# Moving the first recurrence tile's gate reload from the SP queue to the ACT queue, and reordering the SP prologue of the recurrence

A Trainium2 kernel in raw Bass, reviewed for correctness before it was run.

## The reference

~~~python
import numpy as np
import jax
import jax.numpy as jnp
def _softmax(x, axis=-1):
    return jax.nn.softmax(x, axis=axis)
def _gelu(x):
    return jax.nn.gelu(x, approximate=True)
def _silu(x):
    return jax.nn.silu(x)
def _sigmoid(x):
    return jax.nn.sigmoid(x)
def _layernorm(x, axis=-1, eps=1e-05):
    m = jnp.mean(x, axis=axis, keepdims=True)
    v = jnp.var(x, axis=axis, keepdims=True)
    return (x - m) / jnp.sqrt(v + eps)
def _scatter_add(tgt, idx, src, axis=0):
    return tgt.at[idx].add(src)
def _segment_sum(src, seg, n):
    return jax.ops.segment_sum(src, seg, n)
kernel_name = 'mk_cond_resid_d2_seqx_r4_64bf8c'
def setup_inputs(seed: int=0):
    np.random.seed(seed)
    _w = jnp.asarray
    def _rec_inputs():
        import jax
        import jax.numpy as jnp
        _rk = jax.random.key(seed)
        x = -0.0003929 + 0.9999 * jax.random.normal(jax.random.fold_in(_rk, 1), (16, 256, 512), jnp.float32)
        _lenS = 256 - jax.random.randint(jax.random.fold_in(_rk, 7), (16,), 0, max(1, 256 // 4) + 1, jnp.int32)
        _lenS2 = 256 - jax.random.randint(jax.random.fold_in(_rk, 8), (16,), 0, max(1, 256 // 4) + 1, jnp.int32)
        cond_2048 = 0.00782532 + 1.00527 * jax.random.normal(jax.random.fold_in(_rk, 11), (16, 512), jnp.float32)
        return (x, cond_2048)
    x, cond_2048 = _rec_inputs()
    def _L0_cond_setup():
        import jax, jax.numpy as jnp
        import numpy as np
        HEADS = 16
        EPS = 1e-06
        def _rms_norm(x, g):
            xf = x.astype(jnp.float32)
            y = xf * jax.lax.rsqrt(jnp.mean(xf * xf, axis=-1, keepdims=True) + EPS)
            return y.astype(x.dtype) * g
        key = jax.random.key(seed)
        ks = jax.random.split(key, 6)
        b, n, dim, emb_dim = (4, 512, 512, 512)
        d_head = dim // HEADS
        return {'x': jax.random.normal(ks[0], (b, n, dim), jnp.float32), 'emb': jax.random.normal(ks[1], (b, 1, emb_dim), jnp.float32), 'W_emb': jax.random.normal(ks[2], (emb_dim, 2 * dim), jnp.float32) * emb_dim ** (-0.5), 'b_emb': jnp.zeros((2 * dim,), jnp.float32), 'g_norm': jnp.ones((dim,), jnp.float32), 'W_qkv': jax.random.normal(ks[3], (dim, 3 * dim), jnp.float32) * dim ** (-0.5), 'g_q': jnp.ones((d_head,), jnp.float32), 'g_k': jnp.ones((d_head,), jnp.float32), 'W_out': jax.random.normal(ks[4], (dim, dim), jnp.float32) * dim ** (-0.5)}
    _L0_cond_all = _L0_cond_setup()
    _L0_cond_in = {k: v for k, v in _L0_cond_all.items() if k in ('W_emb', 'b_emb', 'g_norm', 'W_qkv', 'g_q', 'g_k', 'W_out')}
    del _L0_cond_all
    def _L1_cond_setup():
        import jax, jax.numpy as jnp
        import numpy as np
        B, T, D = (16, 128, 512)
        key = jax.random.key(seed)
        k0, k1, k2, k3 = jax.random.split(key, 4)
        scale = 1.0 / np.sqrt(D)
        return {'initial_state': jax.random.normal(k0, (B, D), jnp.float32), 'inputs': jax.random.normal(k1, (B, T, D), jnp.float32), 'W_ih': jax.random.normal(k2, (D, 3 * D), jnp.float32) * scale, 'W_hh': jax.random.normal(k3, (D, 3 * D), jnp.float32) * scale, 'b_ih': jnp.zeros((3 * D,), jnp.float32), 'b_hh': jnp.zeros((3 * D,), jnp.float32)}
    _L1_cond_all = _L1_cond_setup()
    _L1_cond_in = {k: v for k, v in _L1_cond_all.items() if k in ('W_ih', 'W_hh', 'b_ih', 'b_hh')}
    del _L1_cond_all
    return {'x': x, 'cond_2048': cond_2048, 'L0_cond_W_emb': _L0_cond_in['W_emb'], 'L0_cond_b_emb': _L0_cond_in['b_emb'], 'L0_cond_g_norm': _L0_cond_in['g_norm'], 'L0_cond_W_qkv': _L0_cond_in['W_qkv'], 'L0_cond_g_q': _L0_cond_in['g_q'], 'L0_cond_g_k': _L0_cond_in['g_k'], 'L0_cond_W_out': _L0_cond_in['W_out'], 'L1_cond_W_ih': _L1_cond_in['W_ih'], 'L1_cond_W_hh': _L1_cond_in['W_hh'], 'L1_cond_b_ih': _L1_cond_in['b_ih'], 'L1_cond_b_hh': _L1_cond_in['b_hh']}
def reference(x, cond_2048, L0_cond_W_emb, L0_cond_b_emb, L0_cond_g_norm, L0_cond_W_qkv, L0_cond_g_q, L0_cond_g_k, L0_cond_W_out, L1_cond_W_ih, L1_cond_W_hh, L1_cond_b_ih, L1_cond_b_hh):
    import jax
    import jax.numpy as jnp
    def _L0_cond_ref(x, emb, W_emb, b_emb, g_norm, W_qkv, g_q, g_k, W_out):
        import jax, jax.numpy as jnp
        import numpy as np
        HEADS = 16
        EPS = 1e-06
        def _rms_norm(x, g):
            xf = x.astype(jnp.float32)
            y = xf * jax.lax.rsqrt(jnp.mean(xf * xf, axis=-1, keepdims=True) + EPS)
            return y.astype(x.dtype) * g
        b, n, dim = x.shape
        h = HEADS
        d = dim // h
        scale_shift = emb @ W_emb + b_emb
        scale, shift = jnp.split(scale_shift, 2, axis=-1)
        xn = _rms_norm(x, g_norm) * (1.0 + scale) + shift
        qkv = xn @ W_qkv
        qkv = qkv.reshape(b, n, 3, h, d)
        q, k, v = jnp.moveaxis(qkv, 2, 0)
        q = jnp.swapaxes(q, 1, 2)
        k = jnp.swapaxes(k, 1, 2)
        v = jnp.swapaxes(v, 1, 2)
        q = _rms_norm(q, g_q)
        k = _rms_norm(k, g_k)
        logits = jnp.einsum('bhqd,bhkd->bhqk', q, k) * d ** (-0.5)
        attn = jax.nn.softmax(logits, axis=-1)
        o = jnp.einsum('bhqk,bhkd->bhqd', attn, v)
        o = jnp.swapaxes(o, 1, 2).reshape(b, n, dim)
        return o + o @ W_out
    def _L1_cond_ref(initial_state, inputs, W_ih, W_hh, b_ih, b_hh):
        import jax, jax.numpy as jnp
        import numpy as np
        B, T, D = (16, 128, 512)
        def cell(h, x):
            gi = x @ W_ih + b_ih
            gh = h @ W_hh + b_hh
            i_r, i_z, i_n = jnp.split(gi, 3, axis=-1)
            h_r, h_z, h_n = jnp.split(gh, 3, axis=-1)
            r = jax.nn.sigmoid(i_r + h_r)
            z = jax.nn.sigmoid(i_z + h_z)
            n = jnp.tanh(i_n + r * h_n)
            h_new = (1.0 - z) * n + z * h
            return (h_new, h_new)
        xs = jnp.swapaxes(inputs, 0, 1)
        _, hs = jax.lax.scan(cell, initial_state, xs)
        return jnp.swapaxes(hs, 0, 1)
    x = x + _L0_cond_ref(x, cond_2048[:, None, :], L0_cond_W_emb, L0_cond_b_emb, L0_cond_g_norm, L0_cond_W_qkv, L0_cond_g_q, L0_cond_g_k, L0_cond_W_out)
    x = x + _L1_cond_ref(cond_2048, x, L1_cond_W_ih, L1_cond_W_hh, L1_cond_b_ih, L1_cond_b_hh)
    return x
_drawn_inputs = setup_inputs
def setup_inputs(seed=0):
    import zlib
    import numpy as np
    out = dict(_drawn_inputs(seed))
    spreads = {'L0_cond_b_emb': (0.0, 0.1),
     'L0_cond_g_norm': (1.0, 0.2),
     'L0_cond_g_q': (1.0, 0.6),
     'L0_cond_g_k': (1.0, 0.6),
     'L1_cond_b_ih': (0.0, 0.311),
     'L1_cond_b_hh': (0.0, 0.499)}
    factors = {}
    for name, (base, spread) in spreads.items():
        noise = np.random.default_rng([zlib.crc32(name.encode()), seed]).standard_normal(out[name].shape)
        drawn = base * np.exp(spread * noise) if base else spread * noise
        out[name] = jnp.asarray(drawn.astype(out[name].dtype))
    for name, factor in factors.items():
        out[name] = (out[name] * factor).astype(out[name].dtype)
    return out
~~~

## The kernel before

This version passed the check below.

Parts that the change does not touch are left out, as marked.

~~~python
from contextlib import ExitStack
import concourse.bass as bass
from concourse import mybir
F32 = mybir.dt.float32
F32R = mybir.dt.float32r
BF16 = mybir.dt.bfloat16
ALU = mybir.AluOpType
ACT = mybir.ActivationFunctionType
AXX = mybir.AxisListType.X
NB = 16
T = 256
D = 512
NH = 16
DH = 32
KC = 4
ST = 8
NT = T // ST
NU = NB * 8
NP = NU // 2
EPS = 1e-6
ADDR = 16512
SPACE = 212832
PASS = [("project", 0, 1, 0), ("rows", 1, 0), ("rows", 1, 1)]
# ... lines 24 to 38 left out
BANK = {p: 6 if p[0] in ("project", "out") or p == ("rows", 1, 1) else 7 for p in PASS}
EMPTIED = {}
# ... lines 41 to 44 left out
GP = 2 * KC
FIRST = 12
PIECES = 3 * GP * (NT - 1) - FIRST
START = [min(3 * _t, PIECES) for _t in range(T + 1)]
# ... lines 49 to 54 left out
def cond_resid_kernel(nc, x, cond, W_emb, b_emb, g_norm, W_qkv, g_q, g_k, W_out, W_ih, W_hh, b_ih, b_hh, out):
    gscr = nc.dram_tensor("gscr", [NT, 128, 4, 3, 128], F32, kind="Internal").ap()
    xscr = nc.dram_tensor("xscr", [T, NB, D], F32, kind="Internal").ap()
    xblk = nc.dram_tensor("xblk", [T, NB, D], F32, kind="Internal").ap()
    with ExitStack() as ctx:
        arena = ctx.enter_context(nc.sbuf_tensor("arena", [128, SPACE // 4], F32))
# ... lines 61 to 91 left out
        P = sb("P", [128, 4, 4, T])
# ... lines 93 to 113 left out
        V = sb("V", [128, 2, 2, D])
# ... lines 115 to 117 left out
        PT = sb("PT", [128, 2, 4, 2, 128])
# ... lines 119 to 123 left out
        wstage = sb("wstage", [128, KC, 3 * D])
        cnat = sb("cnat", [NB, D])
        vnat = sb("vnat", [14, 128])
        condT = sb("condT", [128, KC, 32])
        E2 = sb("E2", [128, 2, NB])
        E = sb("E", [128, NB])
        assert base[0] <= a_qk
        base[0] = a_oh
        bhh = sb("bhh", [128, 3 * D])
        base[0] = a_wl
        wout = sb("wout", [128, KC, D])
        base[0] = a_w
        whh = sb("whh", [128, KC, 3 * D])
        GI0 = sb("GI0", [128, ST, 5, 128])
        x1n0 = sb("x1n0", [128, D])
        BN = sb("BN", [128, 128])
        assert base[0] <= a_wi
        base[0] = a_qk
        GI1 = sb("GI1", [128, ST, 5, 128])
        x1T = sb("x1T", [128, 2, 4, KC, 32])
        nat0 = sb("nat0", [128, 3, D])
        assert base[0] <= a_xb
        base[0] = a_wo
        nat1 = sb("nat1", [128, 3, D])
        assert base[0] <= a_wo + 16384
        nat = [nat0, nat1]
        GI = [GI0, GI1]
        base[0] = a_V
        outG = sb("outG", [128, 2, ST, 128])
        assert base[0] <= a_sq
        base[0] = a_P
        v_rz, v_v, v_w, v_n, v_c, v_h = (sb(f"v{k}", [128, 2, 128 if k == 0 else 64]) for k in range(6))
        base[0] = a_sq
        hG = sb("hG", [128, 2, 128])
        hT = sb("hT", [128, 128])
        x1n1 = sb("x1n1", [128, D])
        x1n = [x1n0, x1n1]
        assert base[0] <= a_P
        ps = ctx.enter_context(nc.psum_tensor("ps", [128, 8, 512], F32))
        pS = [ps[:, 0:4, T * e:T * e + T] for e in range(2)]
        pP = ps[:, 4:6, :].rearrange("p a (j k t) -> p (a j) k t", j=2, k=2)
        pO, pR = ps[:, 5, 0:256], ps[:, 7, 0:256]
        pM = ps[:, 7, :]
        F = [ps[:, 6, :], ps[:, 2, :], ps[:, 3, :]]
        pss = ps[:, 6, 0:2 * KC * NB].rearrange("p (m b) -> p m b", b=NB)
        whg = whh.rearrange("p c (g n) -> p c g n", g=3)
        def sem(name):
            return ctx.enter_context(nc.semaphore(name))
        s_x, s_lcd, s_lc, s_lwo, s_bl = (sem(n) for n in ("x", "cond", "consts", "wout", "biases"))
        s_xr = [sem("xres0"), sem("xres1")]
        s_lwe = [sem(f"wemb{c}") for c in range(KC)]
        s_lw = {g: sem(f"wqkv{g}") for g in range(3)}
        s_id, s_cT, s_cTs, s_vn, s_vT, s_cp, s_cd, s_ca, s_ss, s_aff, s_ws, s_wsd, s_woh, s_wi, s_bias = (
            sem(n) for n in ("ident", "cond_turned", "cond_kept", "consts_turned", "consts_kept", "cond_proj", "cond_low", "cond_high", "ss", "aff", "wq_high",
                             "wq_low", "wo_high", "wo_low", "bias_sum"))
        s_ssx, s_rx, s_xs, s_xT, s_xn, s_xh, s_xlo, s_xl0 = (
            sem(n) for n in ("x_squares", "x_rsqrt", "x_scaled", "x_turned", "x_affine", "x_high", "x_low", "x_low_first"))
        s_qkv, s_sq, s_red, s_rq, s_nrm, s_qT, s_v = (
            sem(n) for n in ("projected", "squared", "reduced", "rsqrt", "normed", "turned", "v_kept"))
        s_S, s_mx, s_ex, s_ri, s_rb, s_P, s_pa, s_pd, s_rT, s_pv, s_o, s_oh, s_ol, s_op = (
            sem(n) for n in ("scores", "maxima", "exps", "recips", "recips_wide", "p_turned", "p_low", "p_high", "recips_turned",
                             "pv", "o", "o_high", "o_low", "out_proj"))
        s_ev = {k: sem(f"bank{k}_empty") for k in (6, 7)}
        s_qk0 = [sem("q_kept0"), sem("k_kept0")]
        s_xo = [sem("x1_out0"), sem("x1_out1")]
        s_xb = [sem("x1_blocks_out0"), sem("x1_blocks_out1")]
        s_bz, s_bb, s_b0, s_lwh, s_lwi = (sem(n) for n in ("pool_setup", "bn_load", "h0_load", "whh", "wih"))
        s_1T, s_1k, s_1c, s_g, s_gb, s_sd = (
            sem(n) for n in ("first_x1_turned", "first_x1_kept", "x1_blocks_turned", "gate", "gate_kept", "seeded"))
        s_xl, s_st, s_gl, s_out = ([sem(f"{n}{e}") for e in range(2)] for n in ("x1_load", "gate_out", "gate_in", "h_out"))
        s_sum = [sem("sum0"), sem("sum1")]
        s_tr, s_u, s_w, s_n, s_d, s_h, s_hc, s_og = (
            sem(n) for n in ("rz", "rn", "pre_n", "n", "parts_h", "h", "h_turned", "og"))
        def emptied(eng, piece):
            eng.wait_ge(s_ev[BANK[piece]], EMPTIED[piece])
        def loaded(eng, tt):
            eng.wait_ge(s_gl[tt % 2], 128 * (tt // 2 + 1) + (0 if tt % 2 else 128))
        block = ctx.enter_context(nc.Block())
        @block.sync
        def _(sp):
            x_v = xscr.rearrange("(t s) b d -> t (s b) d", s=ST)
            xb_v = xblk.rearrange("(t s) b d -> t (s b) d", s=ST)
            x_j = xscr.rearrange("(t s) b (j f) -> t j b s f", s=ST, j=4)
            def load_x(b):
                if b:
                    sp.wait_ge(s_xT, 2 * b)
                sp.dma_start(xb, x[b].rearrange("(i p) d -> p i d", p=128)).then_inc(s_x, 16)
            def load_residual(b, i):
                if b:
                    emptied(sp, ("out", b - 1, i))
                sp.dma_start(xres[i], x[b, 128 * i:128 * i + 128, :]).then_inc(s_xr[i], 16)
            def store_x1(b, i):
                emptied(sp, ("out", b, i))
                sp.dma_start(xscr[128 * i:128 * i + 128, b, :], x1s[i]).then_inc(s_xo[i], 16)
            def load_whh(j, k):
                g = (k + 2) % 3
                sp.dma_start(whh[32 * j:32 * j + 32, :, k * D:k * D + D],
                             W_hh[128 * j:128 * j + 128, g * D:g * D + D].rearrange("(c f) n -> f c n", c=KC)).then_inc(s_lwh, 16)
            def store_blocks(b, i):
                emptied(sp, ("out", b, i))
                for a in range(4):
                    sp.dma_start(xblk[128 * i:128 * i + 128, b, 128 * a:128 * a + 128].rearrange("t (c k) -> t c k", c=KC),
                                 x1s[i].rearrange("p (c a k) -> p a c k", c=KC, a=4)[:, a]).then_inc(s_xb[i], 16)
            def load_x1(tt):
                sp.wait_ge(s_xo[0], 16 * NB)
                sp.dma_start(x1n[tt % 2], x_v[tt]).then_inc(s_xl[tt % 2], 16)
            def load_blocks(tt, a):
                if a == 0:
                    sp.wait_ge(s_xb[tt // (NT // 2)], 64 * NB)
                    if tt == 2:
                        sp.wait_ge(s_1T, 1)
                    elif tt > 2:
                        sp.wait_ge(s_1c, tt - 2)
                sp.dma_start(x1n[tt % 2][32 * a:32 * a + 32, :].rearrange("p (r f) -> p r f", r=4),
                             xb_v[tt, :, 128 * a:128 * a + 128].rearrange("(r p) f -> p r f", r=4)).then_inc(s_xl[tt % 2], 16)
            def gi_free(tt):
                sp.wait_ge(s_og, ST * (tt - 1))
                sp.wait_ge(s_h, 2 * ST * (tt - 1))
            def load_gx(tt, j):
                sp.dma_start(GI[tt % 2][32 * j:32 * j + 16, :, 4, :], x_j[tt, j]).then_inc(s_gl[tt % 2], 16)
            def load_gates(tt, j):
                v = gscr[tt].rearrange("(s b) j g f -> j b s (g f)", s=ST)
                sp.wait_ge(s_st[tt % 2], 48 * (tt // 2 + 1))
                sp.dma_start(GI[tt % 2][32 * j:32 * j + 16, :, 1:4, :].rearrange("p s g f -> p s (g f)"),
                             v[j]).then_inc(s_gl[tt % 2], 16)
            def load_first_gate(g):
                sp.wait_ge(s_st[0], 16 * (g + 1))
                for j in range(4):
                    sp.dma_start(GI0[32 * j:32 * j + 16, :, 1 + g, :],
                                 gscr[0, :, j, g, :].rearrange("(s b) f -> b s f", s=ST)).then_inc(s_gl[0], 16)
            def store_gate(tt, g):
                e2 = tt % 2
                sp.wait_ge(s_gb, 3 * tt + g + 1)
                sp.dma_start(gscr[tt, :, :, g, :], nat[e2][:, g, :].rearrange("p (j f) -> p j f", j=4)).then_inc(s_st[e2], 16)
            load_x(0)
            sp.dma_start(cnat, cond).then_inc(s_lcd, 16)
            for c in range(KC):
                sp.dma_start(wemb[:, c, :], W_emb[128 * c:128 * c + 128, :]).then_inc(s_lwe[c], 16)
            sp.dma_start(vnat[0:8, :], b_emb.rearrange("(c p) -> c p", p=128)).then_inc(s_lc, 16)
            sp.dma_start(vnat[8:12, :], g_norm.rearrange("(c p) -> c p", p=128)).then_inc(s_lc, 16)
            for j in range(4):
                sp.dma_start(vnat[12:13, 32 * j:32 * j + 32], g_q.rearrange("(o p) -> o p", o=1)).then_inc(s_lc, 16)
                sp.dma_start(vnat[13:14, 32 * j:32 * j + 32], g_k.rearrange("(o p) -> o p", o=1)).then_inc(s_lc, 16)
            for g in (1, 0, 2):
                sp.dma_start(wstage[:, :, g * D:(g + 1) * D],
                             W_qkv[:, g * D:(g + 1) * D].rearrange("(c p) n -> p c n", p=128)).then_inc(s_lw[g], 16)
            load_x(1)
            sp.dma_start(wout, W_out.rearrange("(c p) n -> p c n", p=128)).then_inc(s_lwo, 16)
            sp.dma_start(bias, b_ih.rearrange("(o n) -> o n", o=1).to_broadcast([128, 3 * D])).then_inc(s_bl, 16)
            sp.dma_start(bhh, b_hh.rearrange("(o n) -> o n", o=1).to_broadcast([128, 3 * D])).then_inc(s_bl, 16)
            for b in range(NB):
                if b + 2 < NB:
                    load_x(b + 2)
                if b == 1:
                    sp.wait_ge(s_wsd, 3 * KC)
                    sp.wait_ge(s_ss, 1)
                    for g in range(3):
                        sp.dma_start(wih[:, :, g * D:(g + 1) * D],
                                     W_ih[:, g * D:(g + 1) * D].rearrange("(c p) n -> p c n", p=128)).then_inc(s_lwi, 16)
                if b == NB - 1:
                    sp.wait_ge(s_qkv, 6 * b + 4)
                    for j in range(4):
                        for k in range(2):
                            load_whh(j, k)
                if b:
                    store_x1(b - 1, 0)
                    load_residual(b, 0)
                    store_blocks(b - 1, 0)
                else:
                    load_residual(0, 0)
                    load_residual(0, 1)
                if b == NB - 1:
                    sp.wait_ge(s_qkv, 6 * NB)
                    sp.wait_ge(s_bz, 1)
                    for j in range(4):
                        sp.dma_start(BN[32 * j:32 * j + 32, :], b_hh[2 * D + 128 * j:2 * D + 128 * j + 128]
                                     .rearrange("(o n) -> o n", o=1).to_broadcast([32, 128])).then_inc(s_bb, 16)
                    for j in range(4):
                        sp.dma_start(hG[32 * j:32 * j + 16, 1, :], cond[:, 128 * j:128 * j + 128]).then_inc(s_b0, 16)
                    for j in range(4):
                        load_whh(j, 2)
                if b:
                    store_x1(b - 1, 1)
                    load_residual(b, 1)
                if b:
                    store_blocks(b - 1, 1)
            store_x1(NB - 1, 0)
            load_x1(0)
            store_blocks(NB - 1, 0)
            sp.wait_ge(s_bz, 9)
            for j in range(4):
                load_gx(0, j)
            for a in range(4):
                load_blocks(1, a)
            store_gate(0, 0)
            load_first_gate(0)
            for a in range(4):
                load_blocks(2, a)
            store_gate(0, 1)
            load_first_gate(1)
            for a in range(4):
                load_blocks(3, a)
            store_gate(0, 2)
            load_first_gate(2)
            store_x1(NB - 1, 1)
            store_gate(1, 0)
            o_v = out.rearrange("b (t s) (j f) -> t j b s f", s=ST, j=4)
            def store_h(tt, j):
                sp.wait_ge(s_og, ST * (tt + 1))
                sp.dma_start(o_v[tt, j], outG[32 * j:32 * j + 16, tt % 2, :, :]).then_inc(s_out[tt % 2], 16)
            for t in range(T):
                tt, s = t // ST, t % ST
                if t:
                    sp.wait_ge(s_og, t)
                if tt and s < 4:
                    store_h(tt - 1, s)
                if tt + 1 < NT:
                    if s == 0 and tt:
                        gi_free(tt + 1)
                    elif s == 0:
                        sp.wait_ge(s_bz, 17)
                    if s < 2:
                        load_gx(tt + 1, 2 * s)
                        load_gx(tt + 1, 2 * s + 1)
                    elif s in (5, 6):
                        load_gates(tt + 1, 2 * s - 10)
                        load_gates(tt + 1, 2 * s - 9)
                if s in (4, 7) and tt + 4 < NT:
                    a = 0 if s == 4 else 2
                    load_blocks(tt + 4, a)
                    load_blocks(tt + 4, a + 1)
                if t == 2 * ST + 4:
                    store_blocks(NB - 1, 1)
                for pt, g, k, turn in pieces(t):
                    if k == GP - 1:
                        store_gate(pt, g)
            for j in range(4):
                store_h(NT - 1, j)
            for e in range(2):
                sp.wait_ge(s_out[e], 64 * (NT // 2))
                sp.wait_ge(s_st[e], 48 * (NT // 2))
                sp.wait_ge(s_xo[e], 16 * NB)
                sp.wait_ge(s_xb[e], 64 * NB)
        @block.tensor
        def _(pe):
            def bank_free(piece):
                if EMPTIED[piece] > 1:
                    pe.wait_ge(s_ev[BANK[piece]], EMPTIED[piece] - 1)
                else:
                    pe.wait_ge(s_aff, 2)
            def x_transpose(b, half, bank):
                v = ps[:, bank, :].rearrange("p (c t) -> p c t", c=2)
                pe.wait_ge(s_xs, 2 * b + 2)
                for k in range(2):
                    for i in range(2):
                        c = 2 * half + k
                        last = pe.transpose(v[:, k, 128 * i:128 * i + 128], xb[:, i, 128 * c:128 * c + 128], ident)
                last.then_inc(s_xT, 1)
            def project(b, i, g, bank, between=None):
                pB = ps[:, bank, :]
                e2 = b % 2
                m = slice(128 * i, 128 * i + 128)
                n = slice(g * D, (g + 1) * D)
                if b:
                    pe.wait_ge(s_xlo, 2 * b + 1)
                if b:
                    terms = [(c, xp, wp) for c in range(KC) for xp, wp in ((xh, wqh), (xl, wqh), (xh, wql))]
                else:
                    terms = [(c, xp, wqh) for c in range(KC) for xp in (xh, xl)] + [(c, xh, wql) for c in range(KC)]
                for k, (c, xp, wp) in enumerate(terms):
                    if k == 9 and between:
                        between()
                    if b == 0 and xp is xl and c in (0, 2):
                        pe.wait_ge((s_xlo, s_xl0)[c // 2], 1)
                    if b == 0 and k == 0:
                        pe.wait_ge(s_xh, 1)
                        pe.wait_ge(s_ws, (2, 1, 3)[g])
                    elif b == 0 and k == 4:
                        pe.wait_ge(s_xh, 2)
                    elif b == 0 and wp is wql:
                        pe.wait_ge(s_wsd, (KC, 0, 2 * KC)[g] + c + 1)
                    last = pe.matmul(pB, xp[e2][:, c, m], wp[:, c, n], start=(k == 0), stop=(k == 3 * KC - 1))
                last.then_inc(s_qkv, 1)
            def turn(b, i, g, bank):
                r = i
                v = ps[:, bank, :].rearrange("p (c t) -> p c t", c=KC)
                pe.wait_ge(s_nrm, nth(b, i, g) + 1)
                for c in range(KC):
                    last = pe.transpose(v[:, c, :], raw[:, r, 128 * c:128 * c + 128], ident)
                last.then_inc(s_qT, 1)
            def scores(p):
                b, i, c = p // 4, p % 4 // 2, 2 * (p % 2)
                if p == 0:
                    pe.wait_ge(s_qk0[1], 2)
                    pe.wait_ge(s_qk0[0], 1)
                elif p % 4 == 0:
                    emptied(pe, ("turn", b, 1, 1))
                    emptied(pe, ("turn", b, 0, 0))
                elif p % 4 == 2:
                    emptied(pe, ("turn", b, 1, 0))
                if p:
                    pe.wait_ge(s_ex, 2 * p)
                for e in range(2):
                    for j in range(4):
                        q = slice(32 * j, 32 * j + 32)
                        last = pe.matmul(pS[e][:, j, :], qT[b % 2][q, i, c + e, :], kT[b % 2][q, :, c + e, :],
                                         start=True, stop=True)
                last.then_inc(s_S, 1)
            def turn_p(U):
                p, e = U // 2, U % 2
                if U == NU - 2:
                    pe.wait_ge(s_ex, NU)
                elif U == 0:
                    pe.wait_ge(s_v, 2)
                for j in range(4):
                    if e and j == 0:
                        pe.wait_ge(s_pa, U)
                    elif e and j == 2:
                        pe.wait_ge(s_pd, U)
                    elif p and j == 2:
                        pe.wait_ge(s_o, p)
                    for k in range(2):
                        last = pe.transpose(pP[:, j, k, :], P[:, U % 4, j, 128 * k:128 * k + 128], ident)
                    if j % 2:
                        last.then_inc(s_P, 1)
            def times_v(p):
                b, c = p // 4, 2 * (p % 2)
                pe.wait_ge(s_pa, 2 * p + 2)
                pe.wait_ge(s_pd, 2 * p + 2)
                if p % 4 == 0 and b:
                    emptied(pe, ("project", b, 0, 2))
# ... lines 455 to 549 left out
            def first_seed():
                loaded(pe, 0)
                for q in range(2):
                    pe.matmul(ps[:, q, 0:192], ident, GI0[:, 0, 0:3, 64 * q:64 * q + 64], start=True, stop=False,
                              skip_group_check=True)
            def gate_piece(tt, g, k):
                G = 3 * tt + g
# ... lines 557 to 604 left out
        def _(v):
# ... lines 606 to 687 left out
            def keep_gate(tt, g, bank):
# ... lines 689 to 692 left out
                elif tt >= 2 and g == 0:
                    v.wait_ge(s_st[e2], 48 * (tt // 2))
                v.tensor_tensor(nat[e2][:, g, :], bank, bias[:, g * D:(g + 1) * D], ALU.add).then_inc(s_gb, 1)
            v.wait_ge(s_cT, 1)
# ... lines 697 to 813 left out
            for t in range(T):
                gi = GI[t // ST % 2][:, t % ST, 3, :]
                h_old, h_new = hG[:, (t + 1) % 2, :], hG[:, t % 2, :]
                f = [slice(0, 64), slice(64, 128)]
# ... lines 818 to 859 left out
        def _(s):
# ... lines 861 to 878 left out
                bank = BANK["project", b, i, g]
                s.wait_ge(s_qkv, 2 * b + k + 1)
                s.wait_ge(s_qT, k - 1)
                s.copy(raw[:, i, :], ps[:, bank, :]).then_inc(s_ev[bank], 1)
            def square_raw(b, i, g):
                k = nth(b, i, g)
                emptied(s, ("project", b, i, g))
                s.wait_ge(s_red, k - 1)
                s.activation(sq[:, i, :], raw[:, i, :], ACT.Square).then_inc(s_sq, 1)
            def keep_turned(b, i, g):
                bank = BANK["turn", b, i, g]
                r = ps[:, bank, :].rearrange("p (c t) -> p c t", c=KC)
                s.wait_ge(s_qT, nth(b, i, g) + 1)
                if b >= 2 and i == 0:
                    s.wait_ge(s_S, 4 * (b - 1))
                if g == 0:
                    s.activation(qT[b % 2][:, i, :, :], r, ACT.Copy, scale=gqs).then_inc(s_ev[bank], 1)
                else:
                    s.copy(kT[b % 2][:, i, :, :], r).then_inc(s_ev[bank], 1)
            def keep_v(b, i):
                bank = BANK["project", b, i, 2]
                s.wait_ge(s_qkv, 6 * b + 5 + i)
                if b >= 2 and i == 0:
                    s.wait_ge(s_pv, 4 * (b - 1))
                s.copy(V[:, b % 2, i, :], ps[:, bank, :]).then_inc(s_ev[bank], 1)
            def exps(p, h):
                s.wait_ge(s_mx, 2 * p + h + 1)
                for e in range(2):
                    for j in (2 * h, 2 * h + 1):
                        last = s.activation(P[:, (2 * p + e) % 4, j, :], pS[e][:, j, :], ACT.Exp,
                                            bias=nmx[:, p % 2, j, e:e + 1], accum_out=rsum[:, p % 2, e, j:j + 1])
                last.then_inc(s_ex, 1)
            def keep_recips(p):
                s.wait_ge(s_rT, p + 1)
                if p >= 2:
                    s.wait_ge(s_ol, p - 1)
                s.copy(rTs[:, p % 2, :], pR).then_inc(s_ev[7], 1)
            def keep_turned_p(U):
                s.wait_ge(s_P, 2 * U + 1)
                if U >= 2:
                    s.wait_ge(s_pv, U // 2)
                s.copy(PT[:, U % 2, 0:2, :, :], pP[:, 0:2, :, :]).then_inc(s_pa, 1)
            def keep_first_x1(bank):
                s.wait_ge(s_1T, 1)
                s.copy(x1T[:, 0].rearrange("p r c t -> p c r t"), bank.rearrange("p (c r t) -> p c r t", c=KC, r=4)).then_inc(s_1k, 1)
            def wq_high(g):
                n = slice(g * D, (g + 1) * D)
                s.wait_ge(s_lw[g], 16)
                s.copy(wqh[:, :, n], wstage[:, :, n]).then_inc(s_ws, 1)
            def square_first(k):
                s.wait_ge(s_qkv, k + 1)
                if k == 2:
                    s.wait_ge(s_red, 1)
                s.activation(sq[:, k % 2, :], ps[:, 2 + k, :], ACT.Square).then_inc(s_sq, 1)
            square(0, 0)
            square(0, 1)
            s.wait_ge(s_cp, 2)
            s.copy(V[:, 1, 1, :], ps[:, 5, :]).then_inc(s_ca, 1)
            wq_high(1)
            x_high(0, 0)
            x_high(0, 1)
            wq_high(0)
            wq_high(2)
            square(1, 0)
            square(1, 1)
            square_first(0)
            square_first(1)
            square_first(2)
            keep_raw(0, 1, 0)
            square_raw(0, 1, 0)
            x_high(1, 0)
            s.wait_ge(s_qT, 3)
            s.activation(qT[0][:, 0, :, :], ps[:, 0, :].rearrange("p (c t) -> p c t", c=KC), ACT.Copy,
                         scale=gqs).then_inc(s_qk0[0], 1)
            exps(0, 0)
            exps(0, 1)
            x_high(1, 1)
            s.wait_ge(s_wi, KC)
            s.copy(wo_h, wout).then_inc(s_woh, 1)
            for p in range(NP):
                b, w = p // 4, p % 4
                n, m = b + 1, b + 2
                if w == 3 and m < NB:
                    x_high(m, 0)
                keep_turned_p(2 * p)
                keep_recips(p)
                if p + 1 < NP:
                    exps(p + 1, 0)
                if n < NB:
                    if w == 0:
                        keep_raw(n, 0, 1)
                        square_raw(n, 0, 1)
                    elif w == 1:
                        keep_turned(n, 0, 1)
                        keep_raw(n, 0, 0)
                        square_raw(n, 0, 0)
                    elif w == 2:
                        keep_turned(n, 0, 0)
                        keep_raw(n, 1, 0)
                        square_raw(n, 1, 0)
                    elif m < NB:
                        keep_v(n, 1)
                elif w == 0:
                    keep_v(b, 1)
                keep_turned_p(2 * p + 1)
                if p + 1 < NP:
                    exps(p + 1, 1)
                if n < NB:
                    if w == 0:
                        if b == 0:
                            keep_turned(0, 1, 0)
                        keep_raw(n, 1, 1)
                        square_raw(n, 1, 1)
                    elif w == 1:
                        keep_turned(n, 1, 1)
                    elif w == 2:
                        keep_v(n, 0)
                    else:
                        keep_turned(n, 1, 0)
                if m < NB:
                    if w < 2:
                        square(m, w)
                    elif w == 3:
                        x_high(m, 1)
            keep_first_x1(F[2])
            for t in range(T):
                def gates(q):
                    s.wait_ge(s_sum[q], t + 1)
                    s.activation(v_rz[:, q, :], ps[:, q, 64:192], ACT.Tanh, scale=0.5).then_inc(s_tr, 1)
                def one_less_z(q):
                    s.wait_ge(s_tr, 2 * t + q + 1)
                    s.activation(v_c[:, q, :], v_rz[:, q, 64:128], ACT.Copy, bias=0.5, scale=-0.5)
                def tanh_n(q):
                    s.wait_ge(s_w, 2 * t + q + 1)
                    s.activation(v_n[:, q, :], v_w[:, q, :], ACT.Tanh).then_inc(s_n, 1)
                def seed(q):
                    if t == T - 1:
                        return
                    if q == 0 and (t + 1) % ST == 0:
                        loaded(s, (t + 1) // ST)
                    s.wait_ge(s_u, 2 * t + q + 1)
                    s.copy(ps[:, q, 0:192].rearrange("p (g f) -> p g f", g=3),
                           GI[(t + 1) // ST % 2][:, (t + 1) % ST, 0:3, 64 * q:64 * q + 64]).then_inc(s_sd, 1)
                gates(0)
                one_less_z(0)
                tanh_n(0)
                gates(1)
                seed(0)
                one_less_z(1)
                tanh_n(1)
                seed(1)
        @block.gpsimd
        def _(g_):
            def rsqrt_x(b):
                g_.wait_ge(s_ssx, 2 * b + 2)
                g_.tensor_scalar(msx, ssx, 1.0 / D, EPS, ALU.mult, ALU.add).then_inc(s_rx, 1)
                g_.wait_ge(s_rx, 2 * b + 1)
                if b:
                    g_.wait_ge(s_xs, 2 * b)
                else:
                    g_.wait_ge(s_id, 4)
                g_.tensor_tensor(rx, msx, mh[:, 0:2], ALU.pow).then_inc(s_rx, 1)
            def x_low(b, half):
                h = slice(2 * half, 2 * half + 2)
                g_.wait_ge(s_xh, 2 * b + half + 1)
                g_.tensor_tensor(xl[b % 2][:, h, :], xf1 if b < 2 and half else xf, xh[b % 2][:, h, :].bitcast(F32), ALU.subtract).then_inc(s_xlo, 1)
            def rsqrt(b, i, g):
                k = nth(b, i, g)
                g_.wait_ge(s_red, k + 1)
                g_.tensor_scalar(msq[:, i, :], ssq[:, i, :], 1.0 / DH, EPS, ALU.mult, ALU.add).then_inc(s_rq, 1)
                g_.wait_ge(s_rq, 2 * k + 1)
                if k >= 2:
                    g_.wait_ge(s_nrm, k - 1)
                g_.tensor_tensor(rq[:, i, :], msq[:, i, :], mh, ALU.pow).then_inc(s_rq, 1)
            def clear(e2, k, n):
                g = GI[e2][:, k:k + n]
                g_.memset(g[:, :, 1:5, :], 0.0).then_inc(s_bz, 1)
                g_.tensor_copy(g[:, :, 0, :], BN.unsqueeze(1).to_broadcast([128, n, 128])).then_inc(s_bz, 1)
            g_.memset(ident, 0.0).then_inc(s_id, 1)
            g_.wait_ge(s_id, 1)
            g_.affine_select(out=ident, in_=ident, compare_op=ALU.not_equal, fill=1.0, base=0, pattern=[[-1, 128]],
                             channel_multiplier=1).then_inc(s_id, 1)
            g_.memset(condT, 0.0).then_inc(s_id, 1)
            g_.memset(mh, -0.5).then_inc(s_id, 1)
            rsqrt_x(0)
            x_low(0, 0)
            rsqrt_x(1)
            rsqrt(0, 0, 1)
            rsqrt(0, 1, 1)
            rsqrt(0, 0, 0)
            x_low(1, 0)
            g_.wait_ge(s_lwo, 16)
            for c in range(KC):
                w = wout[:, c, 128 * c:128 * c + 128]
                g_.tensor_tensor(w, w, ident, ALU.add).then_inc(s_wi, 1)
            x_low(1, 1)
            rsqrt(0, 1, 0)
            g_.wait_ge(s_woh, 1)
            for c in range(KC):
                g_.tensor_tensor(wo_l[:, c, :], wout[:, c, :], wo_h[:, c, :].bitcast(F32), ALU.subtract).then_inc(s_wi, 1)
            for b in range(NB - 1):
                n, m = b + 1, b + 2
                rsqrt(n, 0, 1)
                rsqrt(n, 1, 1)
                rsqrt(n, 0, 0)
                if m < NB:
                    rsqrt_x(m)
                rsqrt(n, 1, 0)
                if m < NB:
                    x_low(m, 0)
                    x_low(m, 1)
            g_.wait_ge(s_red, 4 * NB)
            g_.memset(hG, 0.0).then_inc(s_bz, 1)
            g_.wait_ge(s_qkv, 6 * NB)
            g_.wait_ge(s_bb, 64)
            for k in range(4):
                clear(0, 2 * k, 2)
            g_.wait_ge(s_S, NP)
            for k in range(4):
                clear(1, 2 * k, 2)
            for t in range(T):
                tt, k = t // ST, t % ST
                g_.wait_ge(s_h, 2 * t + 2)
                if k == 0:
                    loaded(g_, tt)
                    if tt >= 2:
                        g_.wait_ge(s_out[tt % 2], 64 * (tt // 2))
                g_.tensor_tensor(outG[:, tt % 2, k, :], hG[:, t % 2, :], GI[tt % 2][:, k, 4, :],
                                 ALU.add).then_inc(s_og, 1)
_INS = ['x', 'cond_2048', 'L0_cond_W_emb', 'L0_cond_b_emb', 'L0_cond_g_norm', 'L0_cond_W_qkv', 'L0_cond_g_q',
        'L0_cond_g_k', 'L0_cond_W_out', 'L1_cond_W_ih', 'L1_cond_W_hh', 'L1_cond_b_ih', 'L1_cond_b_hh']
_OUTS = [((16, 256, 512), 'float32')]
def kernel(**inputs):
    import numpy as _np
    import concourse.bacc as _bacc
    from concourse import mybir as _mybir
    from concourse.bass_utils import run_bass_kernel_spmd as _run
    nc = _bacc.Bacc("TRN2", target_bir_lowering=False, num_devices=1)
    arrays, args = {}, []
    for name in _INS:
        a = _np.ascontiguousarray(inputs[name])
        arrays[f"in_{name}_dram"] = a
        args.append(nc.dram_tensor(f"in_{name}_dram", a.shape, _mybir.dt.from_np(a.dtype), kind="ExternalInput").ap())
    for i, (shape, dtype) in enumerate(_OUTS):
        dt = _mybir.dt.from_np(_np.dtype(dtype))
        args.append(nc.dram_tensor(f"out_{i}_dram", shape, dt, kind="ExternalOutput").ap())
    cond_resid_kernel(nc, *args)
    r = _run(nc, [arrays], core_ids=[0])
    got = tuple(r.results[0][f"out_{i}_dram"] for i in range(len(_OUTS)))
    return got[0]
~~~

## The change

The recurrence can start only when the three input gates of tile 0 have gone out to `gscr` and come back, re-laid out, into `GI0`. The reload used to sit on the SP queue, so each gate's round trip held up the gate stores and block loads queued behind it. The reload now runs on the ACT queue, which is idle between `keep_first_x1` and the first `gates(0)`. SP sends out the tile 0 gates, the last `x1` half and the first gate of tile 1 without stopping, and loads block tile 3 afterwards.

~~~diff
--- before.py
+++ after.py
@@ -245,13 +245,8 @@
                 v = gscr[tt].rearrange("(s b) j g f -> j b s (g f)", s=ST)
                 sp.wait_ge(s_st[tt % 2], 48 * (tt // 2 + 1))
                 sp.dma_start(GI[tt % 2][32 * j:32 * j + 16, :, 1:4, :].rearrange("p s g f -> p s (g f)"),
                              v[j]).then_inc(s_gl[tt % 2], 16)
-            def load_first_gate(g):
-                sp.wait_ge(s_st[0], 16 * (g + 1))
-                for j in range(4):
-                    sp.dma_start(GI0[32 * j:32 * j + 16, :, 1 + g, :],
-                                 gscr[0, :, j, g, :].rearrange("(s b) f -> b s f", s=ST)).then_inc(s_gl[0], 16)
             def store_gate(tt, g):
                 e2 = tt % 2
                 sp.wait_ge(s_gb, 3 * tt + g + 1)
                 sp.dma_start(gscr[tt, :, :, g, :], nat[e2][:, g, :].rearrange("p (j f) -> p j f", j=4)).then_inc(s_st[e2], 16)
@@ -315,19 +310,16 @@
                 load_gx(0, j)
             for a in range(4):
                 load_blocks(1, a)
             store_gate(0, 0)
-            load_first_gate(0)
             for a in range(4):
                 load_blocks(2, a)
             store_gate(0, 1)
-            load_first_gate(1)
+            store_gate(0, 2)
+            store_x1(NB - 1, 1)
+            store_gate(1, 0)
             for a in range(4):
                 load_blocks(3, a)
-            store_gate(0, 2)
-            load_first_gate(2)
-            store_x1(NB - 1, 1)
-            store_gate(1, 0)
             o_v = out.rearrange("b (t s) (j f) -> t j b s f", s=ST, j=4)
             def store_h(tt, j):
                 sp.wait_ge(s_og, ST * (tt + 1))
                 sp.dma_start(o_v[tt, j], outG[32 * j:32 * j + 16, tt % 2, :, :]).then_inc(s_out[tt % 2], 16)
@@ -1000,8 +992,13 @@
                         square(m, w)
                     elif w == 3:
                         x_high(m, 1)
             keep_first_x1(F[2])
+            for g in range(3):
+                s.wait_ge(s_st[0], 16 * (g + 1))
+                for j in range(4):
+                    s.dma_start(GI0[32 * j:32 * j + 16, :, 1 + g, :],
+                                gscr[0, :, j, g, :].rearrange("(s b) f -> b s f", s=ST)).then_inc(s_gl[0], 16)
             for t in range(T):
                 def gates(q):
                     s.wait_ge(s_sum[q], t + 1)
                     s.activation(v_rz[:, q, :], ps[:, q, 64:192], ACT.Tanh, scale=0.5).then_inc(s_tr, 1)
~~~

## The check

The check is the build for the chip, then a run in the instruction-level simulator with its race detector on. The run must end, and the outputs must be finite and agree with the reference within bounds. The ways it can end:

A. it passes
B. a data race: two accesses to the same memory (SBUF, PSUM or DRAM) that nothing orders, a PSUM bank conflict among them
C. a semaphore race: a wait that different increments can meet, or an increment or clear that is not ordered with a wait and can change what the wait sees
D. deadlock or hang: instructions wait on each other for ever, whether the build finds the cycle, the simulator stops, or the run times out
E. NaN or inf turns up in an output or on the way
F. wrong values: finite, but they differ from the reference by more than the check allows
G. a read of memory that was never written or still holds another tile's data, or an access out of bounds
H. the build refuses the kernel: no space, an operand or instruction that the hardware rules do not allow, or a check of the builder such as low-precision accumulation
I. the chip stops the program with an error

## The review, before the run

The review goes by risk: the semaphore that now crosses queues, then memory order, deadlock, counts and layout.

**`s_st[0]`, the gate stores.** Three DMAs add 16 each: `store_gate(0, 0)`, `store_gate(0, 1)` and `store_gate(0, 2)`. The readers are the waits `s.wait_ge(s_st[0], 16 * (g + 1))`, at 16, 32 and 48.

Before the change these waits stood on SP, between the stores. SP could not issue `store_gate(0, 1)` until it had seen 16, nor `store_gate(0, 2)` until it had seen 32. Each threshold could be met by only one set of increments.

Now SP waits only on `s_gb` before a store (`sp.wait_ge(s_gb, 3 * tt + g + 1)`), which says that VectorE filled `nat`. Between stores 0 and 1 stand only the `load_blocks(2, a)` calls, which wait on `s_xb[0]` and `s_1T`. Nothing stands between stores 1 and 2 except `s_gb`. No visible line makes store 1 wait for store 0's completion or for ACT's wait.

A DMA's 16 arrives as separate increments from up to 16 engines. By the Trainium skill's "DMA: Bandwidth & Descriptors" page, completion is not FIFO per issuing engine, and two in-flight DMAs on one semaphore can fill each other's count. For example, 12 increments from store 0 and 4 from store 1 reach 16 while part of gate 0 is unwritten. ACT would then read `gscr[0, :, j, 0, :]` too early. The threshold 32 has the same fault with store 2.

The threshold 48 is sound. It needs all three stores, and the next user, `store_gate(2, 0)`, follows `keep_gate(2, 0)`, which waits for 48.

The rest of the kernel avoids this pattern. `s_lwe` has one semaphore per chunk and `s_lw` one per group. `load_gates` waits only for the full multiple of 48. VectorE's long lead between gates may hide the overlap in time, but a detector that judges ordering needs no bad timing.

**`gscr[0]`.** Written by the SP stores, read by the ACT loads; only the waits above order them. The same gap could be reported as a DRAM race.

**`GI0`.** GpSimd clears it. SP passes `sp.wait_ge(s_bz, 9)` (1 for `hG`, plus 4 × 2) before any tile 0 store. ACT's first wait follows such a store, so the clear precedes the loads. `load_gx(0, j)` writes slot 4 and the loads write slots 1 to 3, so they are disjoint.

**`s_gl[0]`.** Four `load_gx` and twelve ACT loads give 16 × 16 = 256, and `loaded(eng, 0)` asks for 128 + 128 = 256. Mixing these two queues is harmless when the wait is for the total. Tile 2's loads wait in `gi_free(2)`, after tile 0 has been consumed.

**Deadlock.** ACT has no work between `keep_first_x1` and `gates(0)`, which needs seeded sums anyway. Its wait for 48 needs SP's `store_gate(0, 2)`, which sits ahead of the tile 1 store. `load_blocks(3, a)` moves behind `store_gate(1, 0)`. Tile 3's natural place is `x1T` slot 1, which tile 1 holds until its gates finish; only 12 of those 24 pieces run before the loop. No early need for tile 3 is visible, though parts of PE and VectorE are not shown.

**Reuse.** `load_blocks(3, 0)` still waits `s_1c >= 1`, and `store_x1(NB - 1, 1)` still waits `emptied`. `nat[0]` is rewritten only after 48.

**Layout, legality, numerics.** The DMA expressions are unchanged. ACT may issue plain fp32 DMAs, and `s_st`, `s_gl`, `GI0` and `gscr` are in scope. The arithmetic is unchanged.

**Least trust:** the ACT waits for 16 and 32 on `s_st[0]` while later stores may already be adding to it.

Chances: A 0.13, B 0.07, C 0.74, D 0.03, E 0.005, F 0.01, G 0.005, H 0.01, I 0.

Forecast: C.

## The result

The version failed with a semaphore race.

~~~text
SemaphoreRace: SP (I-505) increments semaphore 179:gate_out0 from 16 to 32 and is not ordered after Activation (I-30249)'s wait for it >= 16, which can be met by SP (I-497) (incremented it to 16) and also by this update: on hardware the wait may pass after either.
~~~

## The repair

A later version passed the same check. Against the failing version:

~~~diff
--- before.py
+++ after.py
@@ -185,25 +185,32 @@
                              "pv", "o", "o_high", "o_low", "out_proj"))
         s_ev = {k: sem(f"bank{k}_empty") for k in (6, 7)}
         s_qk0 = [sem("q_kept0"), sem("k_kept0")]
         s_xo = [sem("x1_out0"), sem("x1_out1")]
         s_xb = [sem("x1_blocks_out0"), sem("x1_blocks_out1")]
         s_bz, s_bb, s_b0, s_lwh, s_lwi = (sem(n) for n in ("pool_setup", "bn_load", "h0_load", "whh", "wih"))
         s_1T, s_1k, s_1c, s_g, s_gb, s_sd = (
             sem(n) for n in ("first_x1_turned", "first_x1_kept", "x1_blocks_turned", "gate", "gate_kept", "seeded"))
         s_xl, s_st, s_gl, s_out = ([sem(f"{n}{e}") for e in range(2)] for n in ("x1_load", "gate_out", "gate_in", "h_out"))
+        s_g0 = [sem(f"first_gate_out{g}") for g in range(3)]
         s_sum = [sem("sum0"), sem("sum1")]
         s_tr, s_u, s_w, s_n, s_d, s_h, s_hc, s_og = (
             sem(n) for n in ("rz", "rn", "pre_n", "n", "parts_h", "h", "h_turned", "og"))
         def emptied(eng, piece):
             eng.wait_ge(s_ev[BANK[piece]], EMPTIED[piece])
         def loaded(eng, tt):
             eng.wait_ge(s_gl[tt % 2], 128 * (tt // 2 + 1) + (0 if tt % 2 else 128))
+        def stored(eng, tt):
+            if tt:
+                eng.wait_ge(s_st[tt % 2], 48 * ((tt + 1) // 2))
+            else:
+                for g in range(3):
+                    eng.wait_ge(s_g0[g], 16)
         block = ctx.enter_context(nc.Block())
         @block.sync
         def _(sp):
             x_v = xscr.rearrange("(t s) b d -> t (s b) d", s=ST)
             xb_v = xblk.rearrange("(t s) b d -> t (s b) d", s=ST)
             x_j = xscr.rearrange("(t s) b (j f) -> t j b s f", s=ST, j=4)
             def load_x(b):
                 if b:
                     sp.wait_ge(s_xT, 2 * b)
@@ -237,25 +244,25 @@
                 sp.dma_start(x1n[tt % 2][32 * a:32 * a + 32, :].rearrange("p (r f) -> p r f", r=4),
                              xb_v[tt, :, 128 * a:128 * a + 128].rearrange("(r p) f -> p r f", r=4)).then_inc(s_xl[tt % 2], 16)
             def gi_free(tt):
                 sp.wait_ge(s_og, ST * (tt - 1))
                 sp.wait_ge(s_h, 2 * ST * (tt - 1))
             def load_gx(tt, j):
                 sp.dma_start(GI[tt % 2][32 * j:32 * j + 16, :, 4, :], x_j[tt, j]).then_inc(s_gl[tt % 2], 16)
             def load_gates(tt, j):
                 v = gscr[tt].rearrange("(s b) j g f -> j b s (g f)", s=ST)
-                sp.wait_ge(s_st[tt % 2], 48 * (tt // 2 + 1))
+                stored(sp, tt)
                 sp.dma_start(GI[tt % 2][32 * j:32 * j + 16, :, 1:4, :].rearrange("p s g f -> p s (g f)"),
                              v[j]).then_inc(s_gl[tt % 2], 16)
             def store_gate(tt, g):
                 e2 = tt % 2
                 sp.wait_ge(s_gb, 3 * tt + g + 1)
-                sp.dma_start(gscr[tt, :, :, g, :], nat[e2][:, g, :].rearrange("p (j f) -> p j f", j=4)).then_inc(s_st[e2], 16)
+                sp.dma_start(gscr[tt, :, :, g, :], nat[e2][:, g, :].rearrange("p (j f) -> p j f", j=4)).then_inc(s_st[e2] if tt else s_g0[g], 16)
             load_x(0)
             sp.dma_start(cnat, cond).then_inc(s_lcd, 16)
             for c in range(KC):
                 sp.dma_start(wemb[:, c, :], W_emb[128 * c:128 * c + 128, :]).then_inc(s_lwe[c], 16)
             sp.dma_start(vnat[0:8, :], b_emb.rearrange("(c p) -> c p", p=128)).then_inc(s_lc, 16)
             sp.dma_start(vnat[8:12, :], g_norm.rearrange("(c p) -> c p", p=128)).then_inc(s_lc, 16)
             for j in range(4):
                 sp.dma_start(vnat[12:13, 32 * j:32 * j + 32], g_q.rearrange("(o p) -> o p", o=1)).then_inc(s_lc, 16)
                 sp.dma_start(vnat[13:14, 32 * j:32 * j + 32], g_k.rearrange("(o p) -> o p", o=1)).then_inc(s_lc, 16)
@@ -347,19 +354,19 @@
                 if t == 2 * ST + 4:
                     store_blocks(NB - 1, 1)
                 for pt, g, k, turn in pieces(t):
                     if k == GP - 1:
                         store_gate(pt, g)
             for j in range(4):
                 store_h(NT - 1, j)
             for e in range(2):
                 sp.wait_ge(s_out[e], 64 * (NT // 2))
-                sp.wait_ge(s_st[e], 48 * (NT // 2))
+                stored(sp, NT - 1 - e)
                 sp.wait_ge(s_xo[e], 16 * NB)
                 sp.wait_ge(s_xb[e], 64 * NB)
         @block.tensor
         def _(pe):
             def bank_free(piece):
                 if EMPTIED[piece] > 1:
                     pe.wait_ge(s_ev[BANK[piece]], EMPTIED[piece] - 1)
                 else:
                     pe.wait_ge(s_aff, 2)
@@ -677,19 +684,19 @@
             def turn_blocks(tt):
                 v.wait_ge(s_xl[tt % 2], 64 * (tt // 2 + 1) if tt % 2 else 16 + 64 * (tt // 2))
                 v.transpose(x1T[:, tt % 2].rearrange("p r c t -> p (r c t)"), x1n[tt % 2]).then_inc(s_1c, 1)
             def keep_gate(tt, g, bank):
                 e2 = tt % 2
                 v.wait_ge(s_g, 3 * tt + g + 1)
                 if tt == 1 and g == 0:
                     v.wait_ge(s_op, 2 * NB)
                 elif tt >= 2 and g == 0:
-                    v.wait_ge(s_st[e2], 48 * (tt // 2))
+                    stored(v, tt - 2)
                 v.tensor_tensor(nat[e2][:, g, :], bank, bias[:, g * D:(g + 1) * D], ALU.add).then_inc(s_gb, 1)
             v.wait_ge(s_cT, 1)
             v.wait_ge(s_id, 3)
             v.tensor_copy(condT[:, :, 0:NB], pM[:, 0:KC * NB].rearrange("p (c b) -> p c b", c=KC)).then_inc(s_cTs, 1)
             v.tensor_tensor(E2, ident[:, 0:64].rearrange("p (a b) -> p a b", b=32)[:, :, 0:NB],
                             ident[:, 64:128].rearrange("p (a b) -> p a b", b=32)[:, :, 0:NB], ALU.add).then_inc(s_cTs, 1)
             v.wait_ge(s_cTs, 2)
             v.tensor_tensor(E, E2[:, 0, :], E2[:, 1, :], ALU.add).then_inc(s_cTs, 1)
             x_scale(0)
@@ -988,19 +995,19 @@
                     else:
                         keep_turned(n, 1, 0)
                 if m < NB:
                     if w < 2:
                         square(m, w)
                     elif w == 3:
                         x_high(m, 1)
             keep_first_x1(F[2])
             for g in range(3):
-                s.wait_ge(s_st[0], 16 * (g + 1))
+                s.wait_ge(s_g0[g], 16)
                 for j in range(4):
                     s.dma_start(GI0[32 * j:32 * j + 16, :, 1 + g, :],
                                 gscr[0, :, j, g, :].rearrange("(s b) f -> b s f", s=ST)).then_inc(s_gl[0], 16)
             for t in range(T):
                 def gates(q):
                     s.wait_ge(s_sum[q], t + 1)
                     s.activation(v_rz[:, q, :], ps[:, q, 64:192], ACT.Tanh, scale=0.5).then_inc(s_tr, 1)
                 def one_less_z(q):
                     s.wait_ge(s_tr, 2 * t + q + 1)
~~~

## Which parts matter

Each of these was run through the same check:

- only the part of the repair at lines 194 to 194 (from `s_sum = [sem("sum0"), sem("sum1")]`) of the failing version: failed with a semaphore race, as before
- the repair without its part at lines 246 to 246 (from `sp.wait_ge(s_st[tt % 2], 48 * (tt // 2 + 1))`) of the failing version: deadlocked ("DeadlockException: Deadlock detected! / simulate(): machine quiescent with 53 timeline(s) still parked — deadlock: /   core 0 I-22446: parked on SemWait { wait: SyncWait { sync_type: semaphore, id: 193, ant_name: Some("n"), wait_mode: sem_ge_imm, wait_value: Some(32), wait_reg: None }, receive_overhead_ns: 7 }")
- the repair without its part at lines 252 to 252 (from `sp.dma_start(gscr[tt, :, :, g, :], nat[e2][:, g, :].rearrange("p (j f)`) of the failing version: deadlocked ("DeadlockException: Deadlock detected! / simulate(): machine quiescent with 25 timeline(s) still parked — deadlock: /   core 0 I-22066: parked on SemWait { wait: SyncWait { sync_type: semaphore, id: 190, ant_name: Some("rz"), wait_mode: sem_ge_imm, wait_value: Some(1), wait_reg: None }, receive_overhead_ns: 7 }")
- the repair without its part at lines 356 to 356 (from `sp.wait_ge(s_st[e], 48 * (NT // 2))`) of the failing version: deadlocked ("DeadlockException: Deadlock detected! / simulate(): machine quiescent with 5 timeline(s) still parked — deadlock: /   core 0 I-1824: parked on SemWait { wait: SyncWait { sync_type: semaphore, id: 179, ant_name: Some("gate_out0"), wait_mode: sem_ge_imm, wait_value: Some(768), wait_reg: None }, receive_overhead_ns: 0 }")
- the repair without its part at lines 686 to 997 (from `v.wait_ge(s_st[e2], 48 * (tt // 2))`) of the failing version: deadlocked ("DeadlockException: Deadlock detected! / simulate(): machine quiescent with 25 timeline(s) still parked — deadlock: /   core 0 I-22066: parked on SemWait { wait: SyncWait { sync_type: semaphore, id: 190, ant_name: Some("rz"), wait_mode: sem_ge_imm, wait_value: Some(1), wait_reg: None }, receive_overhead_ns: 7 }")

## Why

**The fault.** Tile 0's three gate stores are DMAs from SP that all count on one semaphore: `store_gate` ends in `.then_inc(s_st[e2], 16)`, and `e2` is 0. The new ACT code reads that running total at three levels, `s.wait_ge(s_st[0], 16 * (g + 1))`, that is 16, 32 and 48.

In the earlier version the same waits stood on SP, in `load_first_gate`. Its wait for 16 came before `store_gate(0, 1)` was issued, and its wait for 32 before `store_gate(0, 2)`. So no later store could be adding while an earlier level was still awaited.

The change moved the waits to ACT and left nothing in their place on SP. Between the first two stores SP now passes only the `load_blocks(2, a)` calls and `sp.wait_ge(s_gb, 3 * tt + g + 1)`. The latter says that VectorE has filled `nat`. It does not say that the previous store has landed, or that ACT has passed its wait.

**The message.** Semaphore 179 is `gate_out0`, which is `s_st[0]`. It is fed first by tile 0, so the increment to 16 (I-497) is `store_gate(0, 0)`, and the one from 16 to 32 (I-505) is `store_gate(0, 1)`. The wait for 16 (I-30249) is ACT's wait at `g = 0`. The second increment is not ordered after that wait, so the wait can be met by either update. By the same reading the wait for 32 has this fault with `store_gate(0, 2)`; the message does not reach it.

**What cures it.** Three lines work together:
- `s_g0`, one semaphore per gate of tile 0;
- the choice `s_st[e2] if tt else s_g0[g]` in `store_gate`;
- ACT's `s.wait_ge(s_g0[g], 16)`.

Each of these semaphores receives one DMA's 16, so the wait means that this gate's store has landed. This is a cure, not a silencing. Adding the semaphores alone failed with the race as before. Leaving out the `store_gate` line deadlocked, with a wait for `rz` at 1: ACT stays at its waits on `s_g0`, which nobody increments, ahead of its first `gates(0)`.

**What only renumbers.** `s_st[0]` no longer gets tile 0's 48, so every even-tile level drops by 48; `stored` holds the new arithmetic. Odd tiles keep theirs.
- Final wait: tiles 2 to 30 give 15 × 48 = 720. The old line asks for 768, and the run without this part was parked on exactly that.
- `load_gates`: for tile 2 the old line asks for 96. Tile 2 supplies 48, and the rest must come from tile 4's stores, which by `START` come later on SP's own queue. That run was parked on `n` at 32. That level is reached by ACT's `tanh_n(1)` at `t` = 15, which stands behind `seed(0)` and its wait for tile 2's loads.
- The last run left out `keep_gate` and the ACT wait together and deadlocked on `rz`. ACT's wait for 16 on `s_st[0]` explains it: the first stores that feed that semaphore are now tile 2's, and `keep_gate(2, 0)` in turn still waits for 48 there. The run does not separate the two lines.

The reordered SP prologue and the reload on ACT stay in the version that passed, so they are not at fault in themselves.

**Not settled.** A single ACT wait for 48 before all twelve loads would need none of the renumbering, at the cost of reloading gate 0 later (not run). Whether the simulated timing ever let a load read `gscr` too early is not shown.

## On a chip

It can do harm. The Trainium skill's "DMA: Bandwidth & Descriptors" page says that a DMA's 16 arrives as separate increments from up to 16 engines, and that two DMAs in flight on one semaphore have made a wait pass early and given stale reads on trn2; here ACT could load part of `gscr[0]` into `GI0` before it was written. Whether two of these stores really overlap in time is not shown.

## The review in hindsight

The review named the cause and the letter. The deciding step was to ask what had held the stores apart before: "SP could not issue `store_gate(0, 1)` until it had seen 16". It then checked each line left between the stores and saw that the `s_gb` wait covers the filling of `nat`, not the completion of the previous store.

It gave the right pair for the wait at 16, and separated 48 as sound from 16 and 32. It also kept the likely timing apart from the ordering: "a detector that judges ordering needs no bad timing".

Its other clearances agree with the repair. The SP order, the mixed queues on `s_gl[0]` and the late `load_blocks(3, a)` are all still in the version that passed. Nothing in the message or the runs contradicts a step of it.

## What to carry to other kernels

When a wait on a shared DMA semaphore moves to another engine, check what the wait did for the queue it left: it may have been the only thing that kept the next increment back. Intermediate levels such as 16 and 32 of 48 are safe only if later DMAs on that semaphore are ordered after the wait for that level or after the increments that it counts; otherwise wait only for the total, or give each DMA in flight its own semaphore. When increments are moved off a semaphore, recount every wait on it, the final one included, since each run here that moved the increments but left a level at its old value ended in a deadlock.
